# Prefetched indices and an early second embedding gather into a borrowed buffer, with the gather and transpose hand-offs rearranged

A Trainium2 kernel in raw Bass, reviewed for correctness before it was run.

## The reference

~~~python
import numpy as np
import jax
import jax.numpy as jnp
def _softmax(x, axis=-1):
    return jax.nn.softmax(x, axis=axis)
def _gelu(x):
    return jax.nn.gelu(x, approximate=True)
def _silu(x):
    return jax.nn.silu(x)
def _sigmoid(x):
    return jax.nn.sigmoid(x)
def _layernorm(x, axis=-1, eps=1e-05):
    m = jnp.mean(x, axis=axis, keepdims=True)
    v = jnp.var(x, axis=axis, keepdims=True)
    return (x - m) / jnp.sqrt(v + eps)
def _scatter_add(tgt, idx, src, axis=0):
    return tgt.at[idx].add(src)
def _segment_sum(src, seg, n):
    return jax.ops.segment_sum(src, seg, n)
kernel_name = 'mk_dlrm_tower_d1_rec_r8_456d15'
def setup_inputs(seed: int=0):
    np.random.seed(seed)
    _w = jnp.asarray
    def _rec_inputs():
        import jax
        import jax.numpy as jnp
        _tk = jax.random.key(seed)
        dense_ctx = jax.random.normal(jax.random.fold_in(_tk, 190), (2048, 16), jnp.float32)
        ids = jnp.stack([jax.random.randint(jax.random.fold_in(_tk, 200 + f), (2048,), 0, v, jnp.int32) for f, v in enumerate([1000, 1000, 12500, 1000, 12500, 1250, 1000, 12500, 1000, 125000, 125000, 12500, 12500, 125000, 125000, 125000, 1250, 1000, 12500, 12500, 1000, 1250, 125000, 1250, 1250, 12500, 1000, 125000, 125000, 1000, 125000, 125000, 1250, 1250, 1000, 125000, 1000, 125000, 1000])], axis=1)
        tbl_0 = 0.05 * jax.random.normal(jax.random.fold_in(_tk, 500 + 0), (1000, 16), jnp.float32)
        tbl_1 = 0.05 * jax.random.normal(jax.random.fold_in(_tk, 500 + 1), (1000, 16), jnp.float32)
        tbl_2 = 0.05 * jax.random.normal(jax.random.fold_in(_tk, 500 + 2), (12500, 16), jnp.float32)
        tbl_3 = 0.05 * jax.random.normal(jax.random.fold_in(_tk, 500 + 3), (1000, 16), jnp.float32)
        tbl_4 = 0.05 * jax.random.normal(jax.random.fold_in(_tk, 500 + 4), (12500, 16), jnp.float32)
        tbl_5 = 0.05 * jax.random.normal(jax.random.fold_in(_tk, 500 + 5), (1250, 16), jnp.float32)
        tbl_6 = 0.05 * jax.random.normal(jax.random.fold_in(_tk, 500 + 6), (1000, 16), jnp.float32)
        tbl_7 = 0.05 * jax.random.normal(jax.random.fold_in(_tk, 500 + 7), (12500, 16), jnp.float32)
        tbl_8 = 0.05 * jax.random.normal(jax.random.fold_in(_tk, 500 + 8), (1000, 16), jnp.float32)
        tbl_9 = 0.05 * jax.random.normal(jax.random.fold_in(_tk, 500 + 9), (125000, 16), jnp.float32)
        tbl_10 = 0.05 * jax.random.normal(jax.random.fold_in(_tk, 500 + 10), (125000, 16), jnp.float32)
        tbl_11 = 0.05 * jax.random.normal(jax.random.fold_in(_tk, 500 + 11), (12500, 16), jnp.float32)
        tbl_12 = 0.05 * jax.random.normal(jax.random.fold_in(_tk, 500 + 12), (12500, 16), jnp.float32)
        tbl_13 = 0.05 * jax.random.normal(jax.random.fold_in(_tk, 500 + 13), (125000, 16), jnp.float32)
        tbl_14 = 0.05 * jax.random.normal(jax.random.fold_in(_tk, 500 + 14), (125000, 16), jnp.float32)
        tbl_15 = 0.05 * jax.random.normal(jax.random.fold_in(_tk, 500 + 15), (125000, 16), jnp.float32)
        tbl_16 = 0.05 * jax.random.normal(jax.random.fold_in(_tk, 500 + 16), (1250, 16), jnp.float32)
        tbl_17 = 0.05 * jax.random.normal(jax.random.fold_in(_tk, 500 + 17), (1000, 16), jnp.float32)
        tbl_18 = 0.05 * jax.random.normal(jax.random.fold_in(_tk, 500 + 18), (12500, 16), jnp.float32)
        tbl_19 = 0.05 * jax.random.normal(jax.random.fold_in(_tk, 500 + 19), (12500, 16), jnp.float32)
        tbl_20 = 0.05 * jax.random.normal(jax.random.fold_in(_tk, 500 + 20), (1000, 16), jnp.float32)
        tbl_21 = 0.05 * jax.random.normal(jax.random.fold_in(_tk, 500 + 21), (1250, 16), jnp.float32)
        tbl_22 = 0.05 * jax.random.normal(jax.random.fold_in(_tk, 500 + 22), (125000, 16), jnp.float32)
        tbl_23 = 0.05 * jax.random.normal(jax.random.fold_in(_tk, 500 + 23), (1250, 16), jnp.float32)
        tbl_24 = 0.05 * jax.random.normal(jax.random.fold_in(_tk, 500 + 24), (1250, 16), jnp.float32)
        tbl_25 = 0.05 * jax.random.normal(jax.random.fold_in(_tk, 500 + 25), (12500, 16), jnp.float32)
        tbl_26 = 0.05 * jax.random.normal(jax.random.fold_in(_tk, 500 + 26), (1000, 16), jnp.float32)
        tbl_27 = 0.05 * jax.random.normal(jax.random.fold_in(_tk, 500 + 27), (125000, 16), jnp.float32)
        tbl_28 = 0.05 * jax.random.normal(jax.random.fold_in(_tk, 500 + 28), (125000, 16), jnp.float32)
        tbl_29 = 0.05 * jax.random.normal(jax.random.fold_in(_tk, 500 + 29), (1000, 16), jnp.float32)
        tbl_30 = 0.05 * jax.random.normal(jax.random.fold_in(_tk, 500 + 30), (125000, 16), jnp.float32)
        tbl_31 = 0.05 * jax.random.normal(jax.random.fold_in(_tk, 500 + 31), (125000, 16), jnp.float32)
        tbl_32 = 0.05 * jax.random.normal(jax.random.fold_in(_tk, 500 + 32), (1250, 16), jnp.float32)
        tbl_33 = 0.05 * jax.random.normal(jax.random.fold_in(_tk, 500 + 33), (1250, 16), jnp.float32)
        tbl_34 = 0.05 * jax.random.normal(jax.random.fold_in(_tk, 500 + 34), (1000, 16), jnp.float32)
        tbl_35 = 0.05 * jax.random.normal(jax.random.fold_in(_tk, 500 + 35), (125000, 16), jnp.float32)
        tbl_36 = 0.05 * jax.random.normal(jax.random.fold_in(_tk, 500 + 36), (1000, 16), jnp.float32)
        tbl_37 = 0.05 * jax.random.normal(jax.random.fold_in(_tk, 500 + 37), (125000, 16), jnp.float32)
        tbl_38 = 0.05 * jax.random.normal(jax.random.fold_in(_tk, 500 + 38), (1000, 16), jnp.float32)
        _rk = jax.random.fold_in(_tk, 7)
        W_top1 = 0.0693375 * jax.random.normal(jax.random.fold_in(_tk, 801), (208, 512), jnp.float32)
        W_top2 = 0.0441942 * jax.random.normal(jax.random.fold_in(_tk, 802), (512, 256), jnp.float32)
        W_top3 = 0.0625 * jax.random.normal(jax.random.fold_in(_tk, 803), (256, 1), jnp.float32)
        b_top1 = jnp.zeros((512,), jnp.float32)
        b_top2 = jnp.zeros((256,), jnp.float32)
        return (dense_ctx, ids, tbl_0, tbl_1, tbl_2, tbl_3, tbl_4, tbl_5, tbl_6, tbl_7, tbl_8, tbl_9, tbl_10, tbl_11, tbl_12, tbl_13, tbl_14, tbl_15, tbl_16, tbl_17, tbl_18, tbl_19, tbl_20, tbl_21, tbl_22, tbl_23, tbl_24, tbl_25, tbl_26, tbl_27, tbl_28, tbl_29, tbl_30, tbl_31, tbl_32, tbl_33, tbl_34, tbl_35, tbl_36, tbl_37, tbl_38, W_top1, b_top1, W_top2, b_top2, W_top3)
    dense_ctx, ids, tbl_0, tbl_1, tbl_2, tbl_3, tbl_4, tbl_5, tbl_6, tbl_7, tbl_8, tbl_9, tbl_10, tbl_11, tbl_12, tbl_13, tbl_14, tbl_15, tbl_16, tbl_17, tbl_18, tbl_19, tbl_20, tbl_21, tbl_22, tbl_23, tbl_24, tbl_25, tbl_26, tbl_27, tbl_28, tbl_29, tbl_30, tbl_31, tbl_32, tbl_33, tbl_34, tbl_35, tbl_36, tbl_37, tbl_38, W_top1, b_top1, W_top2, b_top2, W_top3 = _rec_inputs()
    def _L0_rec_setup():
        import jax, jax.numpy as jnp
        import numpy as np
        B, F, D = (512, 39, 16)
        L0, L1 = (128, 128)
        H1 = L0 // 2
        def _cin_layer(h, h0, W, b):
            z = jnp.einsum('bhd,bmd->bhmd', h, h0)
            z = z.reshape(z.shape[0], -1, z.shape[-1])
            y = jnp.einsum('oc,bcd->bod', W, z) + b[None, :, None]
            return jax.nn.relu(y)
        key = jax.random.key(seed)
        k0, k1, k2, k3, k4 = jax.random.split(key, 5)
        x = jax.random.normal(k0, (B, F, D), dtype=jnp.float32)
        W0 = jax.random.normal(k1, (L0, F * F), dtype=jnp.float32) * 0.02
        b0 = jnp.zeros((L0,), dtype=jnp.float32)
        W1 = jax.random.normal(k2, (L1, H1 * F), dtype=jnp.float32) * 0.02
        b1 = jnp.zeros((L1,), dtype=jnp.float32)
        return {'x': x, 'W0': W0, 'b0': b0, 'W1': W1, 'b1': b1}
    _L0_rec_all = _L0_rec_setup()
    _L0_rec_in = {k: v for k, v in _L0_rec_all.items() if k in ('W0', 'b0', 'W1', 'b1')}
    del _L0_rec_all
    return {'dense_ctx': dense_ctx, 'ids': ids, 'tbl_0': tbl_0, 'tbl_1': tbl_1, 'tbl_2': tbl_2, 'tbl_3': tbl_3, 'tbl_4': tbl_4, 'tbl_5': tbl_5, 'tbl_6': tbl_6, 'tbl_7': tbl_7, 'tbl_8': tbl_8, 'tbl_9': tbl_9, 'tbl_10': tbl_10, 'tbl_11': tbl_11, 'tbl_12': tbl_12, 'tbl_13': tbl_13, 'tbl_14': tbl_14, 'tbl_15': tbl_15, 'tbl_16': tbl_16, 'tbl_17': tbl_17, 'tbl_18': tbl_18, 'tbl_19': tbl_19, 'tbl_20': tbl_20, 'tbl_21': tbl_21, 'tbl_22': tbl_22, 'tbl_23': tbl_23, 'tbl_24': tbl_24, 'tbl_25': tbl_25, 'tbl_26': tbl_26, 'tbl_27': tbl_27, 'tbl_28': tbl_28, 'tbl_29': tbl_29, 'tbl_30': tbl_30, 'tbl_31': tbl_31, 'tbl_32': tbl_32, 'tbl_33': tbl_33, 'tbl_34': tbl_34, 'tbl_35': tbl_35, 'tbl_36': tbl_36, 'tbl_37': tbl_37, 'tbl_38': tbl_38, 'W_top1': W_top1, 'b_top1': b_top1, 'W_top2': W_top2, 'b_top2': b_top2, 'W_top3': W_top3, 'L0_rec_W0': _L0_rec_in['W0'], 'L0_rec_b0': _L0_rec_in['b0'], 'L0_rec_W1': _L0_rec_in['W1'], 'L0_rec_b1': _L0_rec_in['b1']}
def reference(dense_ctx, ids, tbl_0, tbl_1, tbl_2, tbl_3, tbl_4, tbl_5, tbl_6, tbl_7, tbl_8, tbl_9, tbl_10, tbl_11, tbl_12, tbl_13, tbl_14, tbl_15, tbl_16, tbl_17, tbl_18, tbl_19, tbl_20, tbl_21, tbl_22, tbl_23, tbl_24, tbl_25, tbl_26, tbl_27, tbl_28, tbl_29, tbl_30, tbl_31, tbl_32, tbl_33, tbl_34, tbl_35, tbl_36, tbl_37, tbl_38, W_top1, b_top1, W_top2, b_top2, W_top3, L0_rec_W0, L0_rec_b0, L0_rec_W1, L0_rec_b1):
    import jax
    import jax.numpy as jnp
    def _L0_rec_ref(x, W0, b0, W1, b1):
        import jax, jax.numpy as jnp
        import numpy as np
        B, F, D = (512, 39, 16)
        L0, L1 = (128, 128)
        H1 = L0 // 2
        def _cin_layer(h, h0, W, b):
            z = jnp.einsum('bhd,bmd->bhmd', h, h0)
            z = z.reshape(z.shape[0], -1, z.shape[-1])
            y = jnp.einsum('oc,bcd->bod', W, z) + b[None, :, None]
            return jax.nn.relu(y)
        h0 = x
        y0 = _cin_layer(h0, h0, W0, b0)
        next_hidden, direct0 = (y0[:, :H1, :], y0[:, H1:, :])
        direct1 = _cin_layer(next_hidden, h0, W1, b1)
        result = jnp.sum(jnp.concatenate([direct0, direct1], axis=1), axis=-1)
        return result
    e = jnp.stack([tbl_0[ids[:, 0]], tbl_1[ids[:, 1]], tbl_2[ids[:, 2]], tbl_3[ids[:, 3]], tbl_4[ids[:, 4]], tbl_5[ids[:, 5]], tbl_6[ids[:, 6]], tbl_7[ids[:, 7]], tbl_8[ids[:, 8]], tbl_9[ids[:, 9]], tbl_10[ids[:, 10]], tbl_11[ids[:, 11]], tbl_12[ids[:, 12]], tbl_13[ids[:, 13]], tbl_14[ids[:, 14]], tbl_15[ids[:, 15]], tbl_16[ids[:, 16]], tbl_17[ids[:, 17]], tbl_18[ids[:, 18]], tbl_19[ids[:, 19]], tbl_20[ids[:, 20]], tbl_21[ids[:, 21]], tbl_22[ids[:, 22]], tbl_23[ids[:, 23]], tbl_24[ids[:, 24]], tbl_25[ids[:, 25]], tbl_26[ids[:, 26]], tbl_27[ids[:, 27]], tbl_28[ids[:, 28]], tbl_29[ids[:, 29]], tbl_30[ids[:, 30]], tbl_31[ids[:, 31]], tbl_32[ids[:, 32]], tbl_33[ids[:, 33]], tbl_34[ids[:, 34]], tbl_35[ids[:, 35]], tbl_36[ids[:, 36]], tbl_37[ids[:, 37]], tbl_38[ids[:, 38]]], axis=1)
    z = _L0_rec_ref(e, L0_rec_W0, L0_rec_b0, L0_rec_W1, L0_rec_b1)
    z = z.reshape(z.shape[0], -1)
    h = jnp.concatenate([z, dense_ctx], axis=1)
    h = jnp.maximum(h @ W_top1 + b_top1, 0.0)
    h = jnp.maximum(h @ W_top2 + b_top2, 0.0)
    y = h @ W_top3
    return y
_drawn_inputs = setup_inputs
def setup_inputs(seed=0):
    import zlib
    import numpy as np
    out = dict(_drawn_inputs(seed))
    spreads = {'b_top1': (0.0, 0.8),
     'b_top2': (0.0, 0.347),
     'L0_rec_b0': (0.0, 0.1),
     'L0_rec_b1': (0.0, 0.1)}
    factors = {'tbl_0': 8.0,
     'tbl_1': 8.0,
     'tbl_2': 8.0,
     'tbl_3': 8.0,
     'tbl_4': 8.0,
     'tbl_5': 8.0,
     'tbl_6': 8.0,
     'tbl_7': 8.0,
     'tbl_8': 8.0,
     'tbl_9': 8.0,
     'tbl_10': 8.0,
     'tbl_11': 8.0,
     'tbl_12': 8.0,
     'tbl_13': 8.0,
     'tbl_14': 8.0,
     'tbl_15': 8.0,
     'tbl_16': 8.0,
     'tbl_17': 8.0,
     'tbl_18': 8.0,
     'tbl_19': 8.0,
     'tbl_20': 8.0,
     'tbl_21': 8.0,
     'tbl_22': 8.0,
     'tbl_23': 8.0,
     'tbl_24': 8.0,
     'tbl_25': 8.0,
     'tbl_26': 8.0,
     'tbl_27': 8.0,
     'tbl_28': 8.0,
     'tbl_29': 8.0,
     'tbl_30': 8.0,
     'tbl_31': 8.0,
     'tbl_32': 8.0,
     'tbl_33': 8.0,
     'tbl_34': 8.0,
     'tbl_35': 8.0,
     'tbl_36': 8.0,
     'tbl_37': 8.0,
     'tbl_38': 8.0,
     'L0_rec_W0': 8.0,
     'L0_rec_W1': 3.801}
    for name, (base, spread) in spreads.items():
        noise = np.random.default_rng([zlib.crc32(name.encode()), seed]).standard_normal(out[name].shape)
        drawn = base * np.exp(spread * noise) if base else spread * noise
        out[name] = jnp.asarray(drawn.astype(out[name].dtype))
    for name, factor in factors.items():
        out[name] = (out[name] * factor).astype(out[name].dtype)
    return out
~~~

## The kernel before

This version passed the check below.

~~~python
from collections import namedtuple
from contextlib import ExitStack
import concourse.bass as bass
import numpy as np
from concourse import mybir
F32 = mybir.dt.float32
F32R = mybir.dt.float32r
I32 = mybir.dt.int32
ALU = mybir.AluOpType
ACT = mybir.ActivationFunctionType
AX_X = mybir.AxisListType.X
P = 128
B, F, D = 2048, 39, 16
H1, OUT = 64, 128
TILES = B // P
HALVES = 2
DH = D // HALVES
COLS = P * DH
BANK = 512
NBANK = COLS // BANK
GROUPS = 3
P0 = GROUPS * F
SHIFT_BASE_STEP = [(0, 0), (35, 5), (4, 22), (0, 5), (28, 0)]
NX = len(SHIFT_BASE_STEP)
XROWS = max(b + s * (GROUPS - 1) for b, s in SHIFT_BASE_STEP) + F
XD = F * D
PIECES = -(-XD // P)
LAST_PIECE = XD - (PIECES - 1) * P
TAIL_PIECES = -(-(XROWS - 2 * F) * D // P)
assert 0 < TAIL_PIECES < PIECES
X_WRITES = 5
RY, RX, UY, VX = 4, 5, 16, 8
UNITS0 = [[(0, 2), (1, 2)], [(1, 4), (2, 4)], [(3, 4)], [(0, 1), (0, 3)]]
UNITS1 = [[(k, j), (k, j + 1)] for k in range(RX) for j in range(0, RY, 2)]
SPLIT_AT0, SPLIT_AT1 = (2,), (1, 3, 6, 8)
def steps_of(units, split_at):
    return [(units[n - 1] if n - 1 in split_at else None, unit)
            for n, unit in enumerate(units) if n not in split_at]
STEPS0, STEPS1 = steps_of(UNITS0, SPLIT_AT0), steps_of(UNITS1, SPLIT_AT1)
REDUCE_AT = 1
NPLAIN, NSPLIT = 3, 2
AHEAD = 1
HID1, HID2 = 512, 256
M1, M2 = HID1 // P, HID2 // P
QB = B // BANK
TILES_PER_Q = TILES // QB
Count = namedtuple("Count", "units plains splits")
def size(steps):
    splits = sum(split is not None for split, _ in steps)
    return Count(len(steps) + splits, len(steps), splits)
def plus(*counts):
    return Count(*(sum(column) for column in zip(*counts)))
def split_units(steps):
    found, formed = [], 0
    for split, _ in steps:
        if split is not None:
            found.append((formed + 1, split))
        formed += 1 if split is None else 2
    return found
C0, C1 = size(STEPS0), size(STEPS1)
PROLOGUE = Count(0, 0, 0)
L0_ODD = C0
L1_EVEN = plus(C0, C0)
L0_EVEN = L1_LAST = plus(C0, C0, C1)
L1_ODD = plus(C0, C0, C1, C0)
PER_TILE = plus(C0, C0, C1, C1)
assert PER_TILE.plains % NPLAIN == 0 and PER_TILE.splits % NSPLIT == 0
def before(i, turn):
    return Count(*(i * per + at for per, at in zip(PER_TILE, turn)))
def products_of(steps, split):
    return sorted(pair for step in steps for pair in (step[0] if split else step[1]) or ())
PLAIN0, SPLIT0 = products_of(STEPS0, False), products_of(STEPS0, True)
PLAIN1, SPLIT1 = products_of(STEPS1, False), products_of(STEPS1, True)
def interaction_kernel(nc, *, dense_t, ids, tables, w0_plain, w0_split, b0, w1_plain, w1_split, b1,
                       wt1, bt1, wt2, bt2, wt3, ident, out):
    with ExitStack() as ctx:
        def sb(name, shape, dt=F32):
            return ctx.enter_context(nc.sbuf_tensor(name, shape, dt))
        def ps(name, shape):
            return ctx.enter_context(nc.psum_tensor(name, shape, F32))
        def sem(name):
            return ctx.enter_context(nc.semaphore(name))
        x_dram = nc.dram_tensor("x_rows", [TILES, 2 * XD + TAIL_PIECES * P, P], F32, kind="Internal").ap()
        y_dram = nc.dram_tensor("y_rows", [TILES, HALVES, H1, COLS], F32, kind="Internal").ap()
        ident_sb = sb("ident_sb", [P, P])
        ids_now = sb("ids_now", [P, F], I32)
        emb = sb("emb", [P, F * D])
        x_stage = sb("x_stage", [P, PIECES, P])
        x_tiles = sb("x_tiles", [P0, NX, COLS])
        s_tiles = sb("s_tiles", [P, HALVES, RX, COLS])
        t_tiles = sb("t_tiles", [P, HALVES, RY, COLS])
        plain_ring = sb("plain_ring", [P, NPLAIN, 2, COLS])
        split_whole = sb("split_whole", [P, 2, COLS])
        high_ring = sb("high_ring", [P, NSPLIT, 2, COLS], F32R)
        low_ring = sb("low_ring", [P, NSPLIT, 2, COLS], F32R)
        l0_out = sb("l0_out", [P, DH + 1, P])
        l1_out = sb("l1_out", [P, DH + 1, P])
        l0_cols = l0_out[:, 0:DH, :].rearrange("p d b -> p (d b)")
        l1_cols = l1_out[:, 0:DH, :].rearrange("p d b -> p (d b)")
        w0_sb = sb("w0_sb", [P0, len(PLAIN0), OUT])
        w0_high = sb("w0_high", [P0, len(SPLIT0), OUT], F32R)
        w0_low = sb("w0_low", [P0, len(SPLIT0), OUT], F32R)
        w1_sb = sb("w1_sb", [P, len(PLAIN1), OUT])
        w1_high = sb("w1_high", [P, len(SPLIT1), OUT], F32R)
        w1_low = sb("w1_low", [P, len(SPLIT1), OUT], F32R)
        b0_sb = sb("b0_sb", [P, 1])
        b1_sb = sb("b1_sb", [P, 1])
        feat_a = sb("feat_a", [P, B])
        feat_b = sb("feat_b", [P, B])
        wt3_sb = sb("wt3_sb", [P, M2])
        bt1_sb = sb("bt1_sb", [P, M1])
        bt2_sb = sb("bt2_sb", [P, M2])
        w0_plain_in = plain_ring[0:P0, 0, :, :].rearrange("p a c -> p (a c)")[:, 0:2 * len(PLAIN0) * OUT]
        w0_plain_in = w0_plain_in.rearrange("p (o n c) -> p o n c", o=2, c=OUT)
        w0_split_in = plain_ring[0:P0, 1, :, :].rearrange("p a c -> p (a c)")[:, 0:2 * len(SPLIT0) * OUT]
        w0_split_in = w0_split_in.rearrange("p (o n c) -> p o n c", o=2, c=OUT)
        w1_split_in = l1_cols[:, 0:len(SPLIT1) * OUT]
        w1_split_in = w1_split_in.rearrange("p (n c) -> p n c", c=OUT)
        wt1_sb = s_tiles[:, 0, 0, :].rearrange("p (a c) -> p a c", c=HID1)
        wt2_sb = s_tiles[:, 0, 1, :].rearrange("p (a c) -> p a c", c=HID2)
        h1_sb = plain_ring[:, 0:2].rearrange("p b m (q c) -> p b (m q) c", c=BANK)
        h2_sb = split_whole[:].rearrange("p b (m c) -> p b m c", c=BANK)
        y_sb = feat_b[0:1, :]
        ps_x = ps("ps_x", [P, HALVES * COLS])
        ps_0 = ps("ps_0", [P, COLS])
        ps_1 = ps("ps_1", [P, COLS])
        head_banks = [acc[:, q * BANK:(q + 1) * BANK]
                      for acc in (ps_x[:, 0:COLS], ps_x[:, COLS:], ps_0, ps_1) for q in range(2)]
        consts_in = sem("consts_in")
        ids_in = sem("ids_in")
        gathered = sem("gathered")
        gather_begun = sem("gather_begun")
        transpose_begun = sem("transpose_begun")
        weights_summed = sem("weights_summed")
        weights_high = sem("weights_high")
        weights_split = sem("weights_split")
        feat_zeroed = sem("feat_zeroed")
        dense_in = sem("dense_in")
        x_transposed = sem("x_transposed")
        x_staged = sem("x_staged")
        x_written = sem("x_written")
        x_loaded = [sem(f"x_loaded{j}") for j in range(NX)]
        s_loaded = [[sem(f"s_loaded{h}_{k}") for k in range(RX)] for h in range(HALVES)]
        t_loaded = [[sem(f"t_loaded{h}_{j}") for j in range(RY)] for h in range(HALVES)]
        y_written = [sem(f"y_written{h}") for h in range(HALVES)]
        units_formed = sem("units_formed")
        highs_formed = sem("highs_formed")
        lows_formed = sem("lows_formed")
        plains_used = sem("plains_used")
        splits_used = sem("splits_used")
        l0_evacuated = sem("l0_evacuated")
        l1_evacuated = sem("l1_evacuated")
        reduced0 = sem("reduced0")
        reduced1 = sem("reduced1")
        head_weights_in = sem("head_weights_in")
        h1_summed = sem("h1_summed")
        h1_ready = sem("h1_ready")
        h2_summed = sem("h2_summed")
        h2_ready = sem("h2_ready")
        y_summed = sem("y_summed")
        y_ready = sem("y_ready")
        y_out = sem("y_out")
        consts = ((ident_sb, ident), (w0_plain_in, w0_plain), (w0_split_in, w0_split), (b0_sb, b0),
                  (w1_split_in, w1_split), (w1_sb, w1_plain), (b1_sb, b1), (wt3_sb, wt3), (bt1_sb, bt1),
                  (bt2_sb, bt2))
        CONSTS_LANDED = 16 * len(consts)
        block = ctx.enter_context(nc.Block())
        def x_view(i, h, j):
            base, step = SHIFT_BASE_STEP[j]
            rows = x_dram[i]
            return bass.AP(rows.tensor, rows.offset + base * (D * P) + h * COLS,
                           [[D * P, F], [step * D * P, GROUPS], [1, COLS]])
        def s_view(i, h, k):
            rows = x_dram[i]
            return bass.AP(rows.tensor, rows.offset + k * (D * P) + h * COLS,
                           [[0, UY], [RX * D * P, VX], [1, COLS]])
        def t_view(i, h, j):
            rows = y_dram[i, h]
            return bass.AP(rows.tensor, rows.offset + j * COLS, [[RY * COLS, UY], [0, VX], [1, COLS]])
        @block.sync
        def _(sp):
            for dst, src in consts:
                sp.dma_start(dst[:], src).then_inc(consts_in, 16)
            sp.wait_ge(feat_zeroed, 1)
            sp.dma_start(feat_b[0:D, :], dense_t).then_inc(dense_in, 16)
            def write_x(i):
                sp.wait_ge(x_staged, i + 1)
                def write(line, first, count, lines=P):
                    to = x_dram[i, line:line + (count - 1) * P + lines].rearrange("(t p) b -> p t b", p=lines)
                    sp.dma_start(to, x_stage[0:lines, first:first + count, :]).then_inc(x_written, 16)
                for copy in range(2):
                    write(copy * XD, 0, PIECES - 1)
                    write(copy * XD + (PIECES - 1) * P, PIECES - 1, 1, LAST_PIECE)
                write(2 * XD, 0, TAIL_PIECES)
            def load_x(i, h, last_use=None):
                written = i * (16 * X_WRITES) + 16 * X_WRITES
                if last_use is not None:
                    sp.wait_ge(units_formed, last_use)
                sp.wait_ge(x_written, written)
                for j in (2, 0, 1, 4, 3):
                    sp.dma_start(x_tiles[:, j, :], x_view(i, h, j)).then_inc(x_loaded[j], 16)
            def load_s(i, h, turn=None):
                for k in range(RX):
                    if turn is not None:
                        sp.wait_ge(units_formed, turn.units + 2 * (k + 1))
                    sp.dma_start(s_tiles[:, h, k, :], s_view(i, h, k)).then_inc(s_loaded[h][k], 16)
            def write_y(i, h):
                sp.wait_ge(l0_evacuated, 2 * i + h + 1)
                sp.dma_start(y_dram[i, h], l0_cols[0:H1, :]).then_inc(y_written[h], 16)
            def load_t(i, h):
                sp.wait_ge(y_written[h], 16 * (i + 1))
                for j in range(RY):
                    sp.dma_start(t_tiles[:, h, j, :], t_view(i, h, j)).then_inc(t_loaded[h][j], 16)
            write_x(0)
            load_x(0, 0)
            load_s(0, 0)
            load_x(0, 1, C0.units)
            write_y(0, 0)
            load_t(0, 0)
            load_s(0, 1)
            write_y(0, 1)
            load_t(0, 1)
            with sp.Fori(0, TILES - 1) as i:
                write_x(i + 1)
                load_x(i + 1, 0, before(i, L1_EVEN).units)
                load_s(i + 1, 0, before(i, L1_EVEN))
                write_y(i + 1, 0)
                load_t(i + 1, 0)
                load_x(i + 1, 1, before(i, L1_ODD).units)
                load_s(i + 1, 1, before(i, L1_ODD))
                write_y(i + 1, 1)
                load_t(i + 1, 1)
            sp.wait_ge(units_formed, before(TILES - 1, L1_LAST).units)
            sp.dma_start(wt1_sb, wt1).then_inc(head_weights_in, 16)
            sp.dma_start(wt2_sb, wt2).then_inc(head_weights_in, 16)
            sp.wait_ge(y_ready, QB)
            sp.dma_start(out.rearrange("b o -> o b"), y_sb).then_inc(y_out, 16)
            sp.wait_ge(y_out, 16)
        @block.gpsimd
        def _(pool):
            def gather(i):
                pool.dma_start(ids_now[:], ids[i]).then_inc(ids_in, 16)
                pool.wait_ge(ids_in, (i + 1) * 16)
                pool.sem_inc(gather_begun, 1)
                for f in range(F):
                    nc.gpsimd.indirect_dma_start(
                        out=emb[:, f * D:(f + 1) * D], out_offset=None, in_=tables[f],
                        in_offset=bass.IndirectOffsetOnAxis(ap=ids_now[:, f:f + 1], axis=0),
                    ).then_inc(gathered, 16)
            gather(0)
            with pool.Fori(1, TILES) as i:
                pool.wait_ge(gathered, i * (16 * F))
                pool.wait_ge(x_transposed, i)
                gather(i)
        @block.tensor
        def _(pe):
            def transpose_x(i):
                pe.wait_ge(gathered, (i + 1) * (16 * F))
                pe.sem_inc(transpose_begun, 1)
                for t in range(PIECES):
                    lines = P if t < PIECES - 1 else LAST_PIECE
                    last = nc.tensor.transpose(ps_x[0:lines, t * P:(t + 1) * P], emb[:, t * P:t * P + lines],
                                               ident_sb[:])
                last.then_inc(x_transposed, 1)
            def plain(acc, unit, weights, order, slot, rows, first, last):
                for n, pair in enumerate(unit):
                    for q in range(COLS // BANK):
                        cols = slice(q * BANK, (q + 1) * BANK)
                        mm = nc.tensor.matmul(acc[:, cols], weights[:, order.index(pair), :],
                                              plain_ring[0:rows, slot, n, cols],
                                              start=(first and n == 0), stop=(last and n == len(unit) - 1))
                mm.then_inc(plains_used, 1)
            def split(acc, unit, high, low, order, slot, rows, last):
                for n, pair in enumerate(unit):
                    passes = ((high, high_ring), (low, high_ring), (high, low_ring))
                    for m, (weights, ring) in enumerate(passes):
                        for q in range(COLS // BANK):
                            cols = slice(q * BANK, (q + 1) * BANK)
                            mm = nc.tensor.matmul(acc[:, cols], weights[:, order.index(pair), :],
                                                  ring[0:rows, slot, n, cols], start=False,
                                                  stop=(last and n == len(unit) - 1 and m == 2))
                mm.then_inc(splits_used, 1)
            def layer(acc, steps, rows, weights, orders, done, turn):
                whole, high, low = weights
                plains = splits = units = 0
                for step, (split_unit, plain_unit) in enumerate(steps):
                    end = step == len(steps) - 1
                    units += 1 if split_unit is None else 2
                    pe.wait_ge(units_formed, done.units + units)
                    plain(acc, plain_unit, whole, orders[0], (turn.plains + plains) % NPLAIN, rows,
                          step == 0, end and split_unit is None)
                    plains += 1
                    if split_unit is not None:
                        pe.wait_ge(lows_formed, done.splits + (splits + 1))
                        split(acc, split_unit, high, low, orders[1], (turn.splits + splits) % NSPLIT, rows, end)
                        splits += 1
            def layer0(i, turn):
                layer(ps_0, STEPS0, P0, (w0_sb, w0_high, w0_low), (PLAIN0, SPLIT0), before(i, turn), turn)
            def layer1(i, turn):
                layer(ps_1, STEPS1, P, (w1_sb, w1_high, w1_low), (PLAIN1, SPLIT1), before(i, turn), turn)
            pe.wait_ge(consts_in, CONSTS_LANDED)
            transpose_x(0)
            pe.wait_ge(weights_split, 2)
            layer0(0, PROLOGUE)
            with pe.Fori(0, TILES - 1) as i:
                pe.wait_ge(l0_evacuated, i * HALVES + 1)
                layer0(i, L0_ODD)
                pe.wait_ge(x_staged, i + 1)
                transpose_x(i + 1)
                pe.wait_ge(l1_evacuated, i * HALVES + 1)
                layer1(i, L1_EVEN)
                pe.wait_ge(l0_evacuated, i * HALVES + 2)
                layer0(i, L0_EVEN)
                pe.wait_ge(l1_evacuated, i * HALVES + 2)
                layer1(i, L1_ODD)
            i = TILES - 1
            pe.wait_ge(l0_evacuated, i * HALVES + 1)
            layer0(i, L0_ODD)
            pe.wait_ge(l1_evacuated, i * HALVES + 1)
            layer1(i, L1_EVEN)
            pe.wait_ge(l1_evacuated, i * HALVES + 2)
            layer1(i, L1_LAST)
            def head1(q):
                cols = slice(q * BANK, (q + 1) * BANK)
                pe.wait_ge(reduced0, TILES_PER_Q * HALVES * (q + 1) + 1)
                pe.wait_ge(reduced1, TILES_PER_Q * HALVES * (q + 1) + 1)
                for m in range(M1):
                    if q > 0:
                        pe.wait_ge(h1_ready, M1 * (q - 1) + m + 1)
                    for kt, feat in enumerate((feat_a, feat_b)):
                        last = nc.tensor.matmul(head_banks[m], wt1_sb[:, kt, m * P:(m + 1) * P], feat[:, cols],
                                                start=(kt == 0), stop=(kt == 1))
                    last.then_inc(h1_summed, 1)
            def head2(q):
                pe.wait_ge(h1_ready, M1 * (q + 1))
                for m in range(M2):
                    if q > 0:
                        pe.wait_ge(h2_ready, M2 * (q - 1) + m + 1)
                    for kt in range(M1):
                        last = nc.tensor.matmul(head_banks[M1 + m], wt2_sb[:, kt, m * P:(m + 1) * P],
                                                h1_sb[:, q % 2, kt, :], start=(kt == 0), stop=(kt == M1 - 1))
                    last.then_inc(h2_summed, 1)
            def head3(q):
                pe.wait_ge(h2_ready, M2 * (q + 1))
                if q == 0:
                    pe.wait_ge(l1_evacuated, TILES * HALVES + 1)
                else:
                    pe.wait_ge(y_ready, q)
                for kt in range(M2):
                    last = nc.tensor.matmul(head_banks[M1 + M2][0:1, :], wt3_sb[:, kt:kt + 1],
                                            h2_sb[:, q % 2, kt, :], start=(kt == 0), stop=(kt == M2 - 1))
                last.then_inc(y_summed, 1)
            pe.wait_ge(dense_in, 16)
            pe.wait_ge(head_weights_in, 32)
            pe.wait_ge(x_staged, TILES)
            pe.wait_ge(l0_evacuated, TILES * HALVES)
            for q in range(QB + 2):
                if q < QB:
                    head1(q)
                if 1 <= q <= QB:
                    head2(q - 1)
                if q >= 2:
                    head3(q - 2)
        @block.scalar
        def _(act):
            def stage_x(i):
                act.wait_ge(x_transposed, i + 1)
                whole = (PIECES - 1) * P
                nc.scalar.activation(x_stage[:, 0:PIECES - 1, :].rearrange("p t b -> p (t b)"), ps_x[:, 0:whole],
                                     ACT.Copy)
                nc.scalar.activation(x_stage[0:LAST_PIECE, PIECES - 1, :], ps_x[0:LAST_PIECE, whole:whole + P],
                                     ACT.Copy).then_inc(x_staged, 1)
            def highs(steps, rows, i, turn, which):
                done = before(i, turn)
                for order, (formed, unit) in list(enumerate(split_units(steps)))[which]:
                    act.wait_ge(units_formed, done.units + formed)
                    if not isinstance(done.splits, int) or done.splits + order >= NSPLIT:
                        act.wait_ge(splits_used, done.splits + (order + 1 - NSPLIT))
                    nc.scalar.activation(high_ring[0:rows, (turn.splits + order) % NSPLIT, 0:len(unit), :],
                                         split_whole[0:rows, 0:len(unit), :], ACT.Copy).then_inc(highs_formed, 1)
            def highs0(i, turn):
                highs(STEPS0, P0, i, turn, slice(None))
            def highs1(i, turn, which):
                highs(STEPS1, P, i, turn, which)
            def evacuate0(i, turn):
                act.wait_ge(splits_used, before(i, turn).splits + C0.splits)
                nc.scalar.activation(l0_cols, ps_0[:], ACT.Relu, bias=b0_sb[:]).then_inc(l0_evacuated, 1)
            def evacuate1(i, turn):
                act.wait_ge(splits_used, before(i, turn).splits + C1.splits)
                nc.scalar.activation(l1_cols, ps_1[:], ACT.Relu, bias=b1_sb[:]).then_inc(l1_evacuated, 1)
            act.sem_inc(l1_evacuated, 1)
            act.wait_ge(consts_in, CONSTS_LANDED)
            nc.scalar.activation(w1_high[:], w1_split_in, ACT.Copy).then_inc(weights_high, 1)
            act.wait_ge(weights_summed, 2)
            nc.scalar.activation(w0_high[:], w0_split_in[:, 0, :, :], ACT.Copy).then_inc(weights_high, 1)
            stage_x(0)
            highs0(0, PROLOGUE)
            act.wait_ge(reduced0, 1)
            evacuate0(0, PROLOGUE)
            with act.Fori(0, TILES - 1) as i:
                highs0(i, L0_ODD)
                highs1(i, L1_EVEN, slice(0, AHEAD))
                act.wait_ge(y_written[0], (i + 1) * 16)
                act.wait_ge(reduced0, i * HALVES + 2)
                evacuate0(i, L0_ODD)
                act.wait_ge(x_written, (i + 1) * (16 * X_WRITES))
                stage_x(i + 1)
                highs1(i, L1_EVEN, slice(AHEAD, None))
                act.wait_ge(reduced1, i * HALVES + 1)
                evacuate1(i, L1_EVEN)
                highs0(i, L0_EVEN)
                highs1(i, L1_ODD, slice(0, AHEAD))
                act.wait_ge(y_written[1], (i + 1) * 16)
                act.wait_ge(reduced0, i * HALVES + 3)
                evacuate0(i, L0_EVEN)
                highs1(i, L1_ODD, slice(AHEAD, None))
                act.wait_ge(reduced1, i * HALVES + 2)
                evacuate1(i, L1_ODD)
            i = TILES - 1
            highs0(i, L0_ODD)
            highs1(i, L1_EVEN, slice(0, AHEAD))
            act.wait_ge(y_written[0], (i + 1) * 16)
            act.wait_ge(reduced0, i * HALVES + 2)
            evacuate0(i, L0_ODD)
            highs1(i, L1_EVEN, slice(AHEAD, None))
            act.wait_ge(reduced1, i * HALVES + 1)
            evacuate1(i, L1_EVEN)
            highs1(i, L1_LAST, slice(None))
            act.wait_ge(reduced1, i * HALVES + 2)
            evacuate1(i, L1_LAST)
            def take1(q):
                if q >= 2:
                    act.wait_ge(h2_summed, M2 * (q - 1))
                for m in range(M1):
                    act.wait_ge(h1_summed, M1 * q + m + 1)
                    nc.scalar.activation(h1_sb[:, q % 2, m, :], head_banks[m], ACT.Relu,
                                         bias=bt1_sb[:, m:m + 1]).then_inc(h1_ready, 1)
            def take2(q):
                if q >= 2:
                    act.wait_ge(y_summed, q - 1)
                for m in range(M2):
                    act.wait_ge(h2_summed, M2 * q + m + 1)
                    nc.scalar.activation(h2_sb[:, q % 2, m, :], head_banks[M1 + m], ACT.Relu,
                                         bias=bt2_sb[:, m:m + 1]).then_inc(h2_ready, 1)
            for q in range(QB + 1):
                if q < QB:
                    take1(q)
                if q >= 1:
                    take2(q - 1)
        @block.vector
        def _(dve):
            def form(out, unit, left, right, done):
                def operand(tiles, indices):
                    if len(set(indices)) == 1:
                        one = tiles[:, indices[0], :].unsqueeze(1)
                        return one if len(indices) == 1 else one.broadcast_to([one.shape[0], 2, COLS])
                    return tiles[:, indices[0]:indices[1] + 1:indices[1] - indices[0], :]
                nc.vector.tensor_tensor(out[:, 0:len(unit), :], operand(left, [a for a, _ in unit]),
                                        operand(right, [b for _, b in unit]), ALU.mult).then_inc(units_formed, 1)
            def layer(steps, rows, left, right, done, turn, arrived, between=()):
                plains = splits = 0
                for step, (split_unit, plain_unit) in enumerate(steps):
                    if split_unit is not None:
                        arrived(split_unit)
                        if not isinstance(done.splits, int) or done.splits + splits >= 1:
                            dve.wait_ge(lows_formed, done.splits + splits)
                        form(split_whole[0:rows], split_unit, left, right, done)
                    arrived(plain_unit)
                    if not isinstance(done.plains, int) or done.plains + plains >= NPLAIN:
                        dve.wait_ge(plains_used, done.plains + (plains + 1 - NPLAIN))
                    form(plain_ring[0:rows, (turn.plains + plains) % NPLAIN], plain_unit, left, right, done)
                    plains += 1
                    if split_unit is not None:
                        n = len(split_unit)
                        slot = (turn.splits + splits) % NSPLIT
                        splits += 1
                        dve.wait_ge(highs_formed, done.splits + splits)
                        nc.vector.tensor_tensor(low_ring[0:rows, slot, 0:n, :], split_whole[0:rows, 0:n, :],
                                                high_ring[0:rows, slot, 0:n, :].bitcast(F32),
                                                ALU.subtract).then_inc(lows_formed, 1)
                    if step >= REDUCE_AT and step - REDUCE_AT < len(between):
                        between[step - REDUCE_AT]()
            def layer0(i, turn, tile, h):
                waited = set()
                def arrived(unit):
                    for j in sorted({j for pair in unit for j in pair} - waited):
                        dve.wait_ge(x_loaded[j], (tile * HALVES + h + 1) * 16)
                        waited.add(j)
                layer(STEPS0, P0, x_tiles, x_tiles, before(i, turn), turn, arrived)
            def layer1(i, turn, h, between=()):
                waited = set()
                def arrived(unit):
                    for k, j in unit:
                        if ("s", k) not in waited:
                            dve.wait_ge(s_loaded[h][k], (i + 1) * 16)
                        if ("t", j) not in waited:
                            dve.wait_ge(t_loaded[h][j], (i + 1) * 16)
                        waited.update((("s", k), ("t", j)))
                layer(STEPS1, P, s_tiles[:, h], t_tiles[:, h], before(i, turn), turn, arrived, between)
            def reduce_dims(rows, result, i, h, start, done):
                if h == 0:
                    dve.wait_ge(done, i * HALVES + start)
                    rows, result = rows[:, 0:DH, :], rows[:, DH, :]
                else:
                    dve.wait_ge(done, i * HALVES + 1 + start)
                nc.vector.tensor_reduce(result, rows.rearrange("p d b -> p b d"), AX_X, ALU.add).then_inc(done, 1)
            def reduce0(i, h):
                dve.wait_ge(l0_evacuated, i * HALVES + h + 1)
                reduce_dims(l0_out[H1:P], feat_b[H1:P, bass.ds(i * P, P)], i, h, 1, reduced0)
            def reduce1(i, h):
                dve.wait_ge(l1_evacuated, i * HALVES + h + 2)
                reduce_dims(l1_out[:], feat_a[:, bass.ds(i * P, P)], i, h, 1, reduced1)
            nc.vector.memset(feat_b[0:H1, :], 0.0).then_inc(feat_zeroed, 1)
            dve.wait_ge(consts_in, CONSTS_LANDED)
            nc.vector.tensor_tensor(w0_sb[:], w0_plain_in[:, 0], w0_plain_in[:, 1], ALU.add).then_inc(weights_summed, 1)
            nc.vector.tensor_tensor(w0_split_in[:, 0], w0_split_in[:, 0], w0_split_in[:, 1],
                                    ALU.add).then_inc(weights_summed, 1)
            dve.wait_ge(weights_high, 1)
            nc.vector.tensor_tensor(w1_low[:], w1_split_in, w1_high[:].bitcast(F32), ALU.subtract)\
                .then_inc(weights_split, 1)
            dve.wait_ge(weights_high, 2)
            nc.vector.tensor_tensor(w0_low[:], w0_split_in[:, 0], w0_high[:].bitcast(F32), ALU.subtract)\
                .then_inc(weights_split, 1)
            dve.wait_ge(weights_split, 2)
            dve.sem_inc(reduced1, 1)
            dve.sem_inc(reduced0, 1)
            layer0(0, PROLOGUE, 0, 0)
            layer0(0, L0_ODD, 0, 1)
            reduce0(0, 0)
            layer1(0, L1_EVEN, 0, (lambda: reduce0(0, 1),))
            layer0(0, L0_EVEN, 1, 0)
            layer1(0, L1_ODD, 1, (lambda: reduce1(0, 0), lambda: reduce0(1, 0)))
            with dve.Fori(1, TILES - 1) as i:
                layer0(i, L0_ODD, i, 1)
                layer1(i, L1_EVEN, 0, (lambda: reduce1(i - 1, 1), lambda: reduce0(i, 1)))
                layer0(i, L0_EVEN, i + 1, 0)
                layer1(i, L1_ODD, 1, (lambda: reduce1(i, 0), lambda: reduce0(i + 1, 0)))
            i = TILES - 1
            layer0(i, L0_ODD, i, 1)
            layer1(i, L1_EVEN, 0, (lambda: reduce1(i - 1, 1), lambda: reduce0(i, 1)))
            layer1(i, L1_LAST, 1, (lambda: reduce1(i, 0),))
            reduce1(i, 1)
            for q in range(QB):
                dve.wait_ge(y_summed, q + 1)
                nc.vector.tensor_copy(y_sb[:, q * BANK:(q + 1) * BANK],
                                      head_banks[M1 + M2][0:1, :]).then_inc(y_ready, 1)
def shifts(j, r):
    base, step = SHIFT_BASE_STEP[j]
    return [(r + base + step * g) % F for g in range(GROUPS)]
def layer0_rows():
    pairs = PLAIN0 + SPLIT0
    forward = np.full((P0, len(pairs)), -1)
    backward = np.full((P0, len(pairs)), -1)
    seen = set()
    for n, (a, b) in enumerate(pairs):
        for r in range(F):
            for g, (h, m) in enumerate(zip(shifts(a, r), shifts(b, r))):
                if (min(h, m), max(h, m)) in seen:
                    continue
                seen.add((min(h, m), max(h, m)))
                forward[r * GROUPS + g, n] = h * F + m
                if h != m:
                    backward[r * GROUPS + g, n] = m * F + h
    assert len(seen) == F * (F + 1) // 2
    return forward, backward
def layer1_rows():
    pairs = PLAIN1 + SPLIT1
    place = np.full((P, len(pairs)), -1)
    for p in range(P):
        u, v = divmod(p, VX)
        for n, (k, j) in enumerate(pairs):
            if RX * v + k < F:
                place[p, n] = (RY * u + j) * F + RX * v + k
    return place
def rows_or_zero(w, place):
    laid = np.zeros(place.shape + (w.shape[0],), w.dtype)
    laid[place >= 0] = w.T[place[place >= 0]]
    return laid
def kernel(**inputs):
    import concourse.bacc as bacc
    from concourse.bass_utils import run_bass_kernel_spmd
    a = {name: np.asarray(x) for name, x in inputs.items()}
    forward, backward = layer0_rows()
    w0 = np.stack([rows_or_zero(a["L0_rec_W0"], place) for place in (forward, backward)], axis=1)
    w1 = rows_or_zero(a["L0_rec_W1"], layer1_rows())
    w_top1 = np.zeros((P, 2, HID1), a["W_top1"].dtype)
    w_top1[:, 0] = a["W_top1"][H1:H1 + OUT]
    w_top1[0:D, 1] = a["W_top1"][H1 + OUT:]
    w_top1[H1:, 1] = a["W_top1"][0:H1]
    arrays = {
        "dense_t": a["dense_ctx"].T,
        "ids": a["ids"].reshape(TILES, P, F),
        "w0_plain": w0[:, :, :len(PLAIN0)],
        "w0_split": w0[:, :, len(PLAIN0):],
        "b0": a["L0_rec_b0"].reshape(P, 1),
        "w1_plain": w1[:, :len(PLAIN1)],
        "w1_split": w1[:, len(PLAIN1):],
        "b1": a["L0_rec_b1"].reshape(P, 1),
        "wt1": w_top1,
        "bt1": a["b_top1"].reshape(M1, P).T,
        "wt2": a["W_top2"].reshape(M1, P, HID2).transpose(1, 0, 2),
        "bt2": a["b_top2"].reshape(M2, P).T,
        "wt3": a["W_top3"].reshape(M2, P).T,
        "ident": np.eye(P, dtype=np.float32),
    }
    arrays |= {f"tbl_{f}": a[f"tbl_{f}"] for f in range(F)}
    arrays = {f"in_{name}": np.ascontiguousarray(x) for name, x in arrays.items()}
    nc = bacc.Bacc("TRN2", target_bir_lowering=False, num_devices=1)
    aps = {name: nc.dram_tensor(name, x.shape, mybir.dt.from_np(x.dtype), kind="ExternalInput").ap()
           for name, x in arrays.items()}
    out = nc.dram_tensor("out_y", (B, 1), F32, kind="ExternalOutput").ap()
    names = ("dense_t", "ids", "w0_plain", "w0_split", "b0", "w1_plain", "w1_split", "b1", "wt1", "bt1", "wt2", "bt2", "wt3", "ident")
    interaction_kernel(nc, tables=[aps[f"in_tbl_{f}"] for f in range(F)], out=out,
                       **{name: aps[f"in_{name}"] for name in names})
    result = run_bass_kernel_spmd(nc, [arrays], core_ids=[0])
    return result.results[0]["out_y"]
~~~

## The change

The change aims to hide the latency of the first embedding gathers. The indices of tiles 0 and 1 are loaded from the sync queue ahead of the constants, and the gather of tile 1 follows that of tile 0 without waiting for tile 0's transpose. Tile 1's rows go to `emb_1`, a view of `l1_cols` that is idle once the split weights have been consumed and before the first layer-1 evacuation. From tile 2 on, the loop uses `ids_now` and `emb` again, and the tensor engine's first loop trip is peeled so that it can read `emb_1`.

~~~diff
--- before.py
+++ after.py
@@ -83,9 +83,10 @@
         x_dram = nc.dram_tensor("x_rows", [TILES, 2 * XD + TAIL_PIECES * P, P], F32, kind="Internal").ap()
         y_dram = nc.dram_tensor("y_rows", [TILES, HALVES, H1, COLS], F32, kind="Internal").ap()
         ident_sb = sb("ident_sb", [P, P])
         ids_now = sb("ids_now", [P, F], I32)
-        emb = sb("emb", [P, F * D])
+        ids_1 = sb("ids_1", [P, F], I32)
+        emb = sb("emb", [P, XD])
         x_stage = sb("x_stage", [P, PIECES, P])
         x_tiles = sb("x_tiles", [P0, NX, COLS])
         s_tiles = sb("s_tiles", [P, HALVES, RX, COLS])
         t_tiles = sb("t_tiles", [P, HALVES, RY, COLS])
@@ -115,8 +116,9 @@
         w0_split_in = plain_ring[0:P0, 1, :, :].rearrange("p a c -> p (a c)")[:, 0:2 * len(SPLIT0) * OUT]
         w0_split_in = w0_split_in.rearrange("p (o n c) -> p o n c", o=2, c=OUT)
         w1_split_in = l1_cols[:, 0:len(SPLIT1) * OUT]
         w1_split_in = w1_split_in.rearrange("p (n c) -> p n c", c=OUT)
+        emb_1 = l1_cols[:, 0:XD]
         wt1_sb = s_tiles[:, 0, 0, :].rearrange("p (a c) -> p a c", c=HID1)
         wt2_sb = s_tiles[:, 0, 1, :].rearrange("p (a c) -> p a c", c=HID2)
         h1_sb = plain_ring[:, 0:2].rearrange("p b m (q c) -> p b (m q) c", c=BANK)
         h2_sb = split_whole[:].rearrange("p b (m c) -> p b m c", c=BANK)
@@ -127,8 +129,9 @@
         head_banks = [acc[:, q * BANK:(q + 1) * BANK]
                       for acc in (ps_x[:, 0:COLS], ps_x[:, COLS:], ps_0, ps_1) for q in range(2)]
         consts_in = sem("consts_in")
         ids_in = sem("ids_in")
+        first_ids_in = [sem("ids_0_in"), sem("ids_1_in")]
         gathered = sem("gathered")
         gather_begun = sem("gather_begun")
         transpose_begun = sem("transpose_begun")
         weights_summed = sem("weights_summed")
@@ -178,8 +181,10 @@
             rows = y_dram[i, h]
             return bass.AP(rows.tensor, rows.offset + j * COLS, [[RY * COLS, UY], [0, VX], [1, COLS]])
         @block.sync
         def _(sp):
+            for i, to in enumerate((ids_now, ids_1)):
+                sp.dma_start(to[:], ids[i]).then_inc(first_ids_in[i], 16)
             for dst, src in consts:
                 sp.dma_start(dst[:], src).then_inc(consts_in, 16)
             sp.wait_ge(feat_zeroed, 1)
             sp.dma_start(feat_b[0:D, :], dense_t).then_inc(dense_in, 16)
@@ -237,30 +242,33 @@
             sp.dma_start(out.rearrange("b o -> o b"), y_sb).then_inc(y_out, 16)
             sp.wait_ge(y_out, 16)
         @block.gpsimd
         def _(pool):
-            def gather(i):
-                pool.dma_start(ids_now[:], ids[i]).then_inc(ids_in, 16)
-                pool.wait_ge(ids_in, (i + 1) * 16)
+            def gather(ids_of_tile, to):
                 pool.sem_inc(gather_begun, 1)
                 for f in range(F):
                     nc.gpsimd.indirect_dma_start(
-                        out=emb[:, f * D:(f + 1) * D], out_offset=None, in_=tables[f],
-                        in_offset=bass.IndirectOffsetOnAxis(ap=ids_now[:, f:f + 1], axis=0),
+                        out=to[:, f * D:(f + 1) * D], out_offset=None, in_=tables[f],
+                        in_offset=bass.IndirectOffsetOnAxis(ap=ids_of_tile[:, f:f + 1], axis=0),
                     ).then_inc(gathered, 16)
-            gather(0)
-            with pool.Fori(1, TILES) as i:
-                pool.wait_ge(gathered, i * (16 * F))
+            pool.wait_ge(first_ids_in[0], 16)
+            gather(ids_now, emb)
+            pool.wait_ge(first_ids_in[1], 16)
+            pool.wait_ge(weights_split, 2)
+            gather(ids_1, emb_1)
+            with pool.Fori(2, TILES) as i:
                 pool.wait_ge(x_transposed, i)
-                gather(i)
+                pool.dma_start(ids_now[:], ids[i]).then_inc(ids_in, 16)
+                pool.wait_ge(ids_in, (i - 1) * 16)
+                gather(ids_now, emb)
         @block.tensor
         def _(pe):
-            def transpose_x(i):
+            def transpose_x(i, rows=emb):
                 pe.wait_ge(gathered, (i + 1) * (16 * F))
                 pe.sem_inc(transpose_begun, 1)
                 for t in range(PIECES):
                     lines = P if t < PIECES - 1 else LAST_PIECE
-                    last = nc.tensor.transpose(ps_x[0:lines, t * P:(t + 1) * P], emb[:, t * P:t * P + lines],
+                    last = nc.tensor.transpose(ps_x[0:lines, t * P:(t + 1) * P], rows[:, t * P:t * P + lines],
                                                ident_sb[:])
                 last.then_inc(x_transposed, 1)
             def plain(acc, unit, weights, order, slot, rows, first, last):
                 for n, pair in enumerate(unit):
@@ -301,19 +309,22 @@
             pe.wait_ge(consts_in, CONSTS_LANDED)
             transpose_x(0)
             pe.wait_ge(weights_split, 2)
             layer0(0, PROLOGUE)
-            with pe.Fori(0, TILES - 1) as i:
+            def tile(i, next_rows=emb):
                 pe.wait_ge(l0_evacuated, i * HALVES + 1)
                 layer0(i, L0_ODD)
                 pe.wait_ge(x_staged, i + 1)
-                transpose_x(i + 1)
+                transpose_x(i + 1, next_rows)
                 pe.wait_ge(l1_evacuated, i * HALVES + 1)
                 layer1(i, L1_EVEN)
                 pe.wait_ge(l0_evacuated, i * HALVES + 2)
                 layer0(i, L0_EVEN)
                 pe.wait_ge(l1_evacuated, i * HALVES + 2)
                 layer1(i, L1_ODD)
+            tile(0, emb_1)
+            with pe.Fori(1, TILES - 1) as i:
+                tile(i)
             i = TILES - 1
             pe.wait_ge(l0_evacuated, i * HALVES + 1)
             layer0(i, L0_ODD)
             pe.wait_ge(l1_evacuated, i * HALVES + 1)
~~~

## The check

The check is the build for the chip, then a run in the instruction-level simulator with its race detector on. The run must end, and the outputs must be finite and agree with the reference within bounds. The ways it can end:

A. it passes
B. a data race: two accesses to the same memory (SBUF, PSUM or DRAM) that nothing orders, a PSUM bank conflict among them
C. a semaphore race: a wait that different increments can meet, or an increment or clear that is not ordered with a wait and can change what the wait sees
D. deadlock or hang: instructions wait on each other for ever, whether the build finds the cycle, the simulator stops, or the run times out
E. NaN or inf turns up in an output or on the way
F. wrong values: finite, but they differ from the reference by more than the check allows
G. a read of memory that was never written or still holds another tile's data, or an access out of bounds
H. the build refuses the kernel: no space, an operand or instruction that the hardware rules do not allow, or a check of the builder such as low-precision accumulation
I. the chip stops the program with an error

## The review, before the run

**Semaphore `gathered` (least trusted).** Each gather issues F = 39 indirect DMAs, each adding 16, so one tile is worth 624. `transpose_x(0)` waits for `(i + 1) * (16 * F)` = 624, and `transpose_x(1, emb_1)` waits for 1248.

In the old code gather 1 stood behind `pool.wait_ge(gathered, i * (16 * F))` and `pool.wait_ge(x_transposed, i)`. At most 624 could therefore be posted when PE looked for 624.

The new straight-line part has only `pool.wait_ge(first_ids_in[1], 16)` and `pool.wait_ge(weights_split, 2)` between the two gathers. Neither depends on gather 0 or on PE:
- `weights_split` comes from DVE, after `consts_in` and `weights_high`.
- ACT produces both `weights_high` increments before `stage_x(0)`, so nothing in that chain waits for `x_transposed`.

Up to 78 DMAs worth 1248 can thus be in flight on one semaphore while PE waits for 624. For example, 623 of gather 0's single +1s plus one +1 of gather 1 give 624. PE would then transpose an `emb` with part of one 16-column field not yet landed.

Issue from one Pool queue does not close this. The Trainium skill's page "DMA: Bandwidth & Descriptors" says that DMAs on one queue are not ordered at completion, and asks for one semaphore per in-flight slot. The kernel follows that rule elsewhere, with `first_ids_in` split in two and `x_loaded`, `s_loaded` and `t_loaded` split per slot. `gathered` breaks it. A race detector should object to the wait at 624 even if the simulated DMAs happen to finish in order.

**`gathered` in the loop.** For i ≥ 2, `pool.wait_ge(x_transposed, i)` implies that PE passed `gathered` ≥ 624·i. The dropped wait is redundant there. The wait at 1248 is exact, because gather 2 needs `x_transposed` ≥ 2.

**`emb_1` over `l1_cols`.**
- XD = 624 of 1024 columns, so it is in bounds.
- The earlier tenant is `w1_split_in` (8 × 128 = 1024 columns). ACT reads it for `w1_high`, and DVE reads it for `w1_low` after `weights_high` ≥ 1. `weights_split` ≥ 2 covers both readers and the constant DMA.
- The next writer is `evacuate1(0, L1_EVEN)`. ACT runs `stage_x(1)` first, which waits for `x_transposed` ≥ 2, so the transposes from `emb_1` are finished. The evacuation then overwrites all 1024 columns. Safe.

**`emb` and `ids_now`.** Both are next written at i = 2 after `x_transposed` ≥ 2, which implies `gathered` ≥ 1248. All earlier readers and writers are done. Safe.

**`ids_in`.** The first loop trip waits for (2 − 1) × 16 = 16 and trip i waits for (i − 1) × 16, with one DMA per trip. Exact.

**PE peeling.** `tile(0, emb_1)` plus `Fori(1, TILES - 1)` covers tiles 0 to 14, the same as before. Ring slots depend only on `turn`, and `before(0, ...)` yields plain integers. The waits and PSUM accesses are unchanged.

**Deadlock.** Gather 1 needs only indices and weights. Gather 2 needs transpose 1, which needs gather 1 and `x_staged` ≥ 1. No cycle.

**Space.** The tensors sum to about 209.5 KB per partition before the change, and `ids_1` adds 156 B. The roughly 208 KiB (212,992 B) usable figure on the Trainium skill's "SBUF — State Buffer" page still holds them.

**Numerics and layout.** The arithmetic, weight packing and transposes' shapes are unchanged. `emb_1` is an fp32 view with unit column step, like `emb`.

The doubt that remains is how the detector reports the shared count: as a wait that mixed increments can meet, or as an unordered access to `emb`. It could also treat the Pool queue as completing in order, and then the version passes.

Chances: A 20%, B 11%, C 62%, D 2%, E 1%, F 1%, G 1%, H 1%, I 1%.

Forecast: C

## The result

The version failed with a semaphore race.

~~~text
SemaphoreRace: PE (I-703) waits for semaphore $104 gathered >= 624, which can be met by Pool (I-328) (incremented it to 16), Pool (I-331) (incremented it to 32), Pool (I-334) (incremented it to 48), Pool (I-337) (incremented it to 64), Pool (I-340) (incremented it to 80), Pool (I-343) (incremented it to 96), Pool (I-346) (incremented it to 112), Pool (I-349) (incremented it to 128), Pool (I-352) (incremented it to 144), Pool (I-355) (incremented it to 160), Pool (I-358) (incremented it to 176), Pool (I-361) (incremented it to 192), Pool (I-364) (incremented it to 208), Pool (I-367) (incremented it to 224), Pool (I-370) (incremented it to 240), Pool (I-373) (incremented it to 256), Pool (I-376) (incremented it to 272), Pool (I-379) (incremented it to 288), Pool (I-382) (incremented it to 304), Pool (I-385) (incremented it to 320), Pool (I-388) (incremented it to 336), Pool (I-391) (incremented it to 352), Pool (I-394) (incremented it to 368), Pool (I-397) (incremented it to 384), Pool (I-400) (incremented it to 400), Pool (I-403) (incremented it to 416), Pool (I-406) (incremented it to 432), Pool (I-409) (incremented it to 448), Pool (I-412) (incremented it to 464), Pool (I-415) (incremented it to 480), Pool (I-418) (incremented it to 496), Pool (I-421) (incremented it to 512), Po [cut]
~~~

## The repair

A later version passed the same check. Against the failing version:

~~~diff
--- before.py
+++ after.py
@@ -132,6 +132,7 @@
         ids_in = sem("ids_in")
         first_ids_in = [sem("ids_0_in"), sem("ids_1_in")]
         gathered = sem("gathered")
+        gathered_1 = sem("gathered_1")
         gather_begun = sem("gather_begun")
         transpose_begun = sem("transpose_begun")
         weights_summed = sem("weights_summed")
@@ -243,27 +244,26 @@
             sp.wait_ge(y_out, 16)
         @block.gpsimd
         def _(pool):
-            def gather(ids_of_tile, to):
+            def gather(ids_of_tile, to, done):
                 pool.sem_inc(gather_begun, 1)
                 for f in range(F):
                     nc.gpsimd.indirect_dma_start(
                         out=to[:, f * D:(f + 1) * D], out_offset=None, in_=tables[f],
                         in_offset=bass.IndirectOffsetOnAxis(ap=ids_of_tile[:, f:f + 1], axis=0),
-                    ).then_inc(gathered, 16)
+                    ).then_inc(done, 16)
             pool.wait_ge(first_ids_in[0], 16)
-            gather(ids_now, emb)
+            gather(ids_now, emb, gathered)
             pool.wait_ge(first_ids_in[1], 16)
             pool.wait_ge(weights_split, 2)
-            gather(ids_1, emb_1)
+            gather(ids_1, emb_1, gathered_1)
             with pool.Fori(2, TILES) as i:
                 pool.wait_ge(x_transposed, i)
                 pool.dma_start(ids_now[:], ids[i]).then_inc(ids_in, 16)
                 pool.wait_ge(ids_in, (i - 1) * 16)
-                gather(ids_now, emb)
+                gather(ids_now, emb, gathered)
         @block.tensor
         def _(pe):
-            def transpose_x(i, rows=emb):
-                pe.wait_ge(gathered, (i + 1) * (16 * F))
+            def transpose_x(rows):
                 pe.sem_inc(transpose_begun, 1)
                 for t in range(PIECES):
                     lines = P if t < PIECES - 1 else LAST_PIECE
@@ -307,23 +307,25 @@
             def layer1(i, turn):
                 layer(ps_1, STEPS1, P, (w1_sb, w1_high, w1_low), (PLAIN1, SPLIT1), before(i, turn), turn)
             pe.wait_ge(consts_in, CONSTS_LANDED)
-            transpose_x(0)
+            pe.wait_ge(gathered, 16 * F)
+            transpose_x(emb)
             pe.wait_ge(weights_split, 2)
             layer0(0, PROLOGUE)
-            def tile(i, next_rows=emb):
+            def tile(i, next_rows, next_gathered, count):
                 pe.wait_ge(l0_evacuated, i * HALVES + 1)
                 layer0(i, L0_ODD)
                 pe.wait_ge(x_staged, i + 1)
-                transpose_x(i + 1, next_rows)
+                pe.wait_ge(next_gathered, count)
+                transpose_x(next_rows)
                 pe.wait_ge(l1_evacuated, i * HALVES + 1)
                 layer1(i, L1_EVEN)
                 pe.wait_ge(l0_evacuated, i * HALVES + 2)
                 layer0(i, L0_EVEN)
                 pe.wait_ge(l1_evacuated, i * HALVES + 2)
                 layer1(i, L1_ODD)
-            tile(0, emb_1)
+            tile(0, emb_1, gathered_1, 16 * F)
             with pe.Fori(1, TILES - 1) as i:
-                tile(i)
+                tile(i, emb, gathered, (i + 1) * (16 * F))
             i = TILES - 1
             pe.wait_ge(l0_evacuated, i * HALVES + 1)
             layer0(i, L0_ODD)
~~~

## Which parts matter

Each of these was run through the same check:

- only the part of the repair at lines 135 to 135 (from `gather_begun = sem("gather_begun")`) of the failing version: failed with a semaphore race, as before

## Why

**The fault.** Both straight-line gathers count on one semaphore. `gather(ids_now, emb)` and then `gather(ids_1, emb_1)` each issue F = 39 indirect DMAs ending in `).then_inc(gathered, 16)`. One gather is worth 39 × 16 = 624.

PE's `transpose_x(0)` begins with `pe.wait_ge(gathered, (i + 1) * (16 * F))`, which is 624 for tile 0. That is the only wait on `gathered` for 624, so it is the wait the tool names as `PE (I-703)`. It is meant to say that all 39 fields of `emb` have landed.

**Why the count can be met otherwise.** Between the two gathers Pool executes only `pool.wait_ge(first_ids_in[1], 16)` and `pool.wait_ge(weights_split, 2)`.
- The first waits for an index load on the sync queue.
- The second waits for two DVE subtractions, which need the constants and the two `weights_high` increments. ACT issues both of those before `stage_x(0)`.
- Neither waits for gather 0 to land or for PE to pass its wait.

Gather 1 may therefore be in flight while PE still waits for 624, with up to 1248 to be posted on the semaphore. For example, 623 of gather 0's single +1s and one +1 of gather 1 also make 624, with part of one field of `emb` still missing.

In the version before, gather 1 stood behind `pool.wait_ge(gathered, i * (16 * F))` and `pool.wait_ge(x_transposed, i)` with i = 1. No more than 624 could be posted when PE looked for 624. The change dropped both waits for tile 1.

**The message.** The printed list runs from 16 to 512 in steps of 16, which is 32 increments, and is then cut. Those 32 alone cannot be the objection. The version before and the repaired version both let 39 DMAs of one gather add up to 624 under a single wait, and both passed. What differs is whether a second gather may add to the same count. Whether the cut tail lists gather 1's DMAs is not visible.

**The repair.** It works through these lines together:
- `gather(ids_1, emb_1, gathered_1)` with `.then_inc(done, 16)` moves tile 1's increments to their own semaphore. Only gather 0 can then bring `gathered` to 624 before PE passes, because the next gather on it waits for `x_transposed` ≥ 2.
- `tile(0, emb_1, gathered_1, 16 * F)` makes PE wait on that semaphore for tile 1.
- `tile(i, emb, gathered, (i + 1) * (16 * F))` recounts the loop. Trip i transposes tile i + 1. Before that, `gathered` has received tile 0 and tiles 2 to i + 1, which is i + 1 gathers: 1248 on trip 1 and 9360 on trip 14.

The old formula inside `transpose_x` would have asked for 1872 at tile 2, where only 1248 could come. Recounting that wait, which the repair does outside `transpose_x`, is therefore part of the cure; a repair without the recount was not run.

This removes the ambiguity and does not merely silence the checker, since each waited value can now be reached only when the intended rows have landed. The declaration `gathered_1 = sem("gathered_1")` alone failed as before, as expected of a semaphore nobody uses. No other part was run alone.

**Another cure, not run.** `pool.wait_ge(gathered, 16 * F)` before `gather(ids_1, emb_1)` would also keep the counts apart. It would give up the overlap of the two gathers.

**Not settled.** No run shows whether PE actually read an incomplete `emb` in the simulator.

## On a chip

It could do harm, depending on timing: the transpose could read columns of `emb` that have not landed and give wrong values without an error. This rests on the Trainium skill's page "DMA: Bandwidth & Descriptors", which says that DMAs on one queue are not ordered at completion and reports stale data observed when two DMAs in flight shared a semaphore. No chip run of this kernel is shown, so how often the two gathers would overlap there is not known.

## The review in hindsight

The review forecast C and named the wait the tool named. The deciding step was to ask what stands between the two gathers and to follow `weights_split` back: "Neither depends on gather 0 or on PE". From there the arithmetic of 78 DMAs worth 1248 against a wait for 624 gave the fault directly.

It also separated the dropped waits correctly. In the loop, `x_transposed` ≥ i already implies the `gathered` count, so only the straight-line second gather lost its ordering. That agrees with the repair, which leaves the loop's Pool waits as they were.

It left open whether the detector would report a semaphore race or an unordered access to `emb`. The run reported the first. No real flaw shows in the argument.

## What to carry to other kernels

When a change lets a second batch of DMAs start before the first batch's consumer has passed its wait, add up everything that can be posted on the shared semaphore at that moment. If increments of the second batch can be posted before the first batch has fully landed, reaching the waited value no longer says which transfers landed, and issue from one queue does not restore the order. Give each batch in flight its own semaphore, then recount every later wait on the old one, since its total no longer includes the batch that moved away.
